# A change to a kernel

A Trainium2 kernel in raw Bass. Each change is traced through the code before it is run; then its result is given, and at the end why.

## The inputs

The reference program's inputs, by name, type and shape:

~~~text
x: float32 [3125, 256]
src: int32 [53125]
dst: int32 [53125]
edge_type_16: int32 [53125]
L0_gnn_Wf: float32 [16, 256, 256]
L0_gnn_Wb: float32 [16, 256, 256]
L0_gnn_loop_weight: float32 [256, 256]
L0_gnn_forward_bias: float32 [256]
L0_gnn_backward_bias: float32 [256]
L0_gnn_self_bias: float32 [256]
L0_mix_ln1_w: float32 [256]
L0_mix_ln1_b: float32 [256]
L0_mix_Wx: float32 [256, 256]
L0_mix_bx: float32 [256]
L0_mix_Wq: float32 [32, 32]
L0_mix_Wk: float32 [32, 32]
L0_mix_Wv: float32 [32, 32]
L0_mix_Wo: float32 [256, 256]
L0_mix_bo: float32 [256]
L0_mix_ln2_w: float32 [256]
L0_mix_ln2_b: float32 [256]
L0_mix_W1: float32 [1024, 256]
L0_mix_b1: float32 [1024]
L0_mix_W2: float32 [256, 1024]
L0_mix_b2: float32 [256]
L0_ffn_Wr: float32 [256, 8]
L0_ffn_br: float32 [8]
L0_ffn_ln_g: float32 [8, 256]
L0_ffn_ln_b: float32 [8, 256]
L0_ffn_W1: float32 [8, 256, 1024]
L0_ffn_b1: float32 [8, 1024]
L0_ffn_W2: float32 [8, 1024, 256]
L0_ffn_b2: float32 [8, 256]
~~~

## The kernel

This version passes the check below. Parts that the changes do not touch are left out, as marked.

~~~python
import concourse.bass as bass
from concourse import mybir
N, C, E, R = 3125, 256, 53125, 16
P = 128
NT = 25
NP = NT * P
EC = 416
KC, CW = 13, 32
QB, QW = 2, 16
NQ, QK, HW = EC // 8, CW // 8, 8
NG = EC // QW
GK = NT * KC
# ... lines 13 to 17 left out
TE = (P * EC + NT * (P - 1)) // P
# ... lines 19 to 24 left out
                            mybir.dt.float16)
ALU, ACT, AX = mybir.AluOpType, mybir.ActivationFunctionType, mybir.AxisListType
C_ID, C_IOTA, C_TRI, C_ONE, C_VALID = 0, 128, 256, 384, 512
C_TILE, C_PID, C_TOK = C_VALID + NT, C_VALID + NT + TE, C_VALID + NT + TE + 1
C_ROW = C_TOK + NT
C_N = C_ROW + 1
H_LT, H_PL, H_TILE = 0, LT * QB, LT * QB + P * QB
H_N = H_TILE + TE
def constants(np):
    c = np.zeros((P, C_N), np.float32)
    p = np.arange(P)
    c[:, C_ID:C_ID + P] = np.eye(P)
    c[:, C_IOTA:C_IOTA + P] = p[None, :]
    c[:, C_TRI:C_TRI + P] = p[:, None] < p[None, :]
    c[:, C_ONE:C_ONE + P] = 1.0
    rows = np.arange(NT)[None, :] * P + p[:, None]
    c[:, C_VALID:C_VALID + NT] = rows < N
    c[:, C_TILE:C_TILE + TE] = np.arange(TE)[None, :]
    c[:, C_PID] = np.where((p < 96) & (p % 32 < NX), p % 32, -1)
    c[:, C_ROW] = (p < 96) & (p % 32 == 0)
    c[:, C_TOK:C_TOK + NT] = rows
    return c
def half_constants(np):
    row = np.concatenate([np.repeat(np.arange(LT), QB), np.repeat(np.arange(P), QB), np.arange(TE)])
    return np.broadcast_to(row.astype(np.float16), (P, H_N))
class Engine:
    def __init__(self, e, ns, sem):
        self.e, self.ns, self.sem, self.n = e, ns, sem, 0
    def wait(self, sem, value):
        if value > 0:
            self.e.wait_ge(sem, value)
    def link(self, ins):
        ins.then_inc(self.sem, 1)
        self.n += 1
        self.e.wait_ge(self.sem, self.n)
    def mark(self, ins):
        ins.then_inc(self.sem, 1)
        self.n += 1
    def join(self):
        self.e.wait_ge(self.sem, self.n)
    def barrier(self, sem, n, parties=4):
        self.e.drain().then_inc(sem, 1)
        self.e.wait_ge(sem, parties * n)
    def loop(self, n, body, start=0):
        for i in range(start, n):
            body(i)
def build(nc, a, out):
    from contextlib import ExitStack
    ctx = ExitStack()
    ds = bass.ds
    def dram(name, rows, cols, dt=f32):
        return nc.dram_tensor(name, (rows, cols), dt, kind="Internal").ap()
    table = [dram("table_fwd", NP * R, C), dram("table_bwd", NP * R, C)]
    mixd = dram("mix_rows", NP, 2 * C)
    xTd = dram("x_transposed", NP, C)
    xtok = dram("ffn_tokens", NP, C)
    with ctx:
        def sb(name, cols, dt=f32, rows=P):
            return ctx.enter_context(nc.sbuf_tensor(name, [rows, cols], dt))
        nsem = [0]
        scope = []
        def sem(name, whole=False):
            nsem[0] += 1
            s_ = nc.alloc_semaphore(f"{name}_{nsem[0]}")
            if not whole:
                scope.append(s_)
            return s_
        def sems(name, n, whole=False):
            return [sem(f"{name}{i}", whole) for i in range(n)]
        def end_of_block():
            nc.clear_and_free_semaphores(list(scope))
            scope.clear()
            nc.all_engine_barrier()
        arena = sb("arena", 36232)
        X1 = sb("X1", NT * C)
        xn = sb("xn", NT * C)
        cst = sb("cst", C_N)
        work = sb("work", 3074)
        small = sb("small", 860)
        ps = [ctx.enter_context(nc.psum_tensor(f"bank{i}", [P, 512], f32)) for i in range(8)]
# ... lines 105 to 110 stand in the diff
        def sm(n, rows=P):
            so[0] += n
            return small[0:rows, so[0] - n:so[0]]
        st = sm(NT * 6)
        mean, rstd, mean2, rstd2 = sm(NT), sm(NT), sm(NT), sm(NT)
        v1, v2, v3 = sm(NT), sm(NT), sm(NT)
        winv, whas = sm(NT), sm(NT)
        lncol = sm(8)
        b1col = sm(8)
        kmT = sm(2)
        bxcol = sm(2)
        til, base, incl, gst = (sm(NT) for _ in range(4))
        kst, gtc, icol = sm(KC), sm(KC), sm(1)
        gsc = base[:, 0:KC]
        den = sm(2)
        rmax, rsum = sm(HEADS), sm(HEADS)
        brow = sb("brow", 512, bf16, 96)
        rows_o = sb("rows_o", C, bf16, 96)
        rows_2 = sb("rows_2", C, bf16, 96)
        row_sel = sb("row_sel", P, bf16, 96)
        lw = sb("lw", 512)
        kmax = sb("kmax", C)
        Pm = sb("Pm", 512)
        gmap_b = sb("gmap_bwd", TE, i32, 64)
        s_v, s_a = sem("dve", True), sem("act", True)
        V = Engine(None, nc.vector, s_v)
        A = Engine(None, nc.scalar, s_a)
        T = Engine(None, nc.tensor, None)
        G = Engine(None, nc.gpsimd, None)
        S = Engine(None, nc.sync, None)
        vec, act, pe = nc.vector, nc.scalar, nc.tensor
        def ts(out, in0, s1, op0, s2=None, op1=None):
            if op1 is None:
                return vec.tensor_scalar(out, in0, s1, None, op0)
            return vec.tensor_scalar(out, in0, s1, s2, op0, op1)
        def tile_stats(src, t):
            V.mark(vec.bn_stats(st[:, ds(t * 6, 6)], src[:, ds(t * C, C)]))
        def late_norm(a0, a1):
            q = st.rearrange("p (t s) -> p t s", s=6)[:, a0:a1, :]
            return (q[:, :, 1], q[:, :, 2], q[:, :, 4], q[:, :, 5],
                    *(x[:, a0:a1] for x in (mean, rstd, v1, v2, v3)))
        def late_variance(a0, a1):
            me, ve, mo, vo, m, r, x1, x2, x3 = late_norm(a0, a1)
            V.join()
            V.mark(vec.tensor_tensor(m, me, mo, ALU.add))
            V.mark(vec.tensor_tensor(x1, me, mo, ALU.subtract))
            V.link(vec.tensor_tensor(x2, ve, vo, ALU.add))
            V.mark(ts(m, m, 0.5, ALU.mult))
            V.mark(vec.tensor_tensor(x1, x1, x1, ALU.mult))
            V.link(ts(x2, x2, 1.0 / C, ALU.mult, EPS, ALU.add))
            vec.scalar_tensor_tensor(x1, x1, 0.25, x2, ALU.mult, ALU.add).then_inc(s_var, 1)
        def late_rest(a0, a1, i):
            me, ve, mo, vo, m, r, x1, x2, x3 = late_norm(a0, a1)
            V.e.wait_ge(s_root, i)
            V.link(vec.reciprocal(x2, x2))
            V.link(vec.tensor_tensor(x3, x2, x2, ALU.mult))
            V.link(vec.tensor_tensor(x3, x3, x1, ALU.mult))
            V.link(ts(x3, x3, -0.5, ALU.mult, 1.5, ALU.add))
            V.link(vec.tensor_tensor(r, x2, x3, ALU.mult))
            vec.scalar_tensor_tensor(m, m, -1.0, r, ALU.mult, ALU.mult).then_inc(s_nm, 1)
        def first_norm(a0, a1, i):
            V.join()
            q = st.rearrange("p (t s) -> p t s", s=6)[:, a0:a1, :]
            me, ve, mo, vo = q[:, :, 1], q[:, :, 2], q[:, :, 4], q[:, :, 5]
            m, v, d = mean[:, a0:a1], v1[:, a0:a1], v3[:, a0:a1]
            w_, r_, h_ = wp1[:, :, a0:a1], rp1[:, :, a0:a1], hp1[:, :, a0:a1]
            V.mark(vec.tensor_tensor(m, me, mo, ALU.add))
            V.mark(vec.tensor_tensor(d, me, mo, ALU.subtract))
            V.link(vec.tensor_tensor(v, ve, vo, ALU.add))
            V.mark(ts(m, m, 0.5, ALU.mult))
            V.mark(vec.tensor_tensor(d, d, d, ALU.mult))
            V.link(ts(v, v, 1.0 / C, ALU.mult))
            V.link(vec.scalar_tensor_tensor(v, d, 0.25, v, ALU.mult, ALU.add))
            V.link(ts(w_[:, 0, :], v, EPS, ALU.add))
            vec.scalar_tensor_tensor(w_[:, 1, :], w_[:, 0, :], EPS, v, ALU.mult, ALU.add).then_inc(s_var, 1)
            V.e.wait_ge(s_root, i)
            V.link(vec.reciprocal(r_, r_))
            V.link(vec.tensor_tensor(h_, r_, r_, ALU.mult))
            V.link(vec.tensor_tensor(h_, h_, w_, ALU.mult))
            V.link(ts(h_, h_, -0.5, ALU.mult, 1.5, ALU.add))
# ... lines 191 to 219 left out
        RING, OHS, GS = 32, 8, 16
        W = C + 1
# ... lines 222 to 335 left out
        def edge_places(d):
# ... lines 337 to 342 left out
            V.link(vec.scalar_tensor_tensor(incl, til, 1.0, iota[:, 0:NT], ALU.add, ALU.add))
# ... lines 344 to 358 left out
            V.link(vec.tensor_tensor(lb3, lb3, kst.unsqueeze(2).broadcast_to([P, KC, NT]), ALU.subtract))
# ... lines 360 to 364 left out
            V.link(vec.tensor_tensor(run_i.rearrange(n3, c=CW), run.rearrange(n3, c=CW),
                                     u_.unsqueeze(2).broadcast_to([P, GK, CW]), ALU.add))
# ... lines 367 to 402 left out
        def edge_onehots(d, g, step):
# ... lines 404 to 407 left out
            def columns(y, rows):
                return y.rearrange("p (b c) -> p b c", c=QB).unsqueeze(2).broadcast_to([P, w // QB, rows, QB])
            def numbers(y):
                return y.rearrange("p (l c) -> p l c", c=QB).unsqueeze(1).broadcast_to(
# ... lines 412 to 503 left out
                    chunk_mm(e, 0, q, 6 + kk % 2)
                if q % QK == 1 and 0 <= q // QK - 1 < KC:
                    chunk_T(e, 0, q // QK - 1, 3)
                if q % QK == 3 and 0 <= q // QK - 1 < KC:
                    slots_mm(e, 0, q // QK - 1)
        def late_sort_mm(e, s):
            if s in LATE:
                q = LATE[s]
                if q % QK == 0:
                    e.wait_ge(s_ft, KC + q // QK)
                chunk_mm(e, 1, q, 0)
            if s in LATE_T:
                chunk_T(e, 1, LATE_T[s], 0)
            if s in LATE_MM:
                slots_mm(e, 1, LATE_MM[s])
        def chunk_out(d, k, bank):
            kk = d * KC + k
            A.e.wait_ge(s_l1, QK * (kk + 1))
            A.wait(s_l1t, kk - 1)
            act.activation(sorts[d].L1C[kk % 2], ps[bank][:, 0:2 * LT], ACT.Copy).then_inc(s_l1c, 1)
        def chunk_T_out(d, k, bank):
            kk = d * KC + k
            A.e.wait_ge(s_l1t, kk + 1)
            A.wait(s_l2, kk - 1)
            act.activation(sorts[d].FT[kk % 2], ps[bank][0:LT, 0:2 * P], ACT.Copy).then_inc(s_ft, 1)
        def sort_copies(s):
            for q in halves(s):
                if q < NQ and q % QK == QK - 1:
                    chunk_out(0, q // QK, 6 + q // QK % 2)
                if q % QK == 1 and 0 <= q // QK - 1 < KC:
                    chunk_T_out(0, q // QK - 1, 3)
        def late_sort_copies(s):
            if s in LATE and LATE[s] % QK == QK - 1:
                chunk_out(1, LATE[s] // QK, 0)
            if s in LATE_T:
                chunk_T_out(1, LATE_T[s], 0)
        xT = [work[:, j * C:(j + 1) * C] for j in range(2)]
        zk = [work[:, 1024 + j * W:1024 + (j + 1) * W] for j in range(3)]
        zT = [work[:, 1795 + j * C:1795 + (j + 1) * C] for j in range(2)]
        kmb = work[:, 2307:2307 + C]
        dg = [work[:, 2563 + j * P:2563 + (j + 1) * P] for j in range(2)]
        s_xn, s_tp, s_xT, s_pj, s_po, s_lp, s_la = (sem(n) for n in
            ("xn_ready", "transposed", "transposes_out", "proj_mm", "proj_out", "loop_mm", "loop_added"))
        s_td = sems("table_dma", 4)
        s_xk, s_xl, s_xr = sems("xT_kept", 2), sems("xT_again", 2), sems("xT_for_loop", 2)
        s_var, s_root = sem("var"), sem("root")
        def evacuate(s):
            if s % 2 == 0:
                A.wait(s_td[s % 8 // 2], 16 * (s // 8))
            A.e.wait_ge(s_pj, s + 1)
            act.activation(ar(STG0 + s % 8 * 512, 512), ps[4 + s % 2][:, :], ACT.Copy).then_inc(s_po, 1)
        def project(d, s):
            t, c = s // 8, s % 8
            T.wait(s_po, s - 1)
            for k in range(2):
                last = pe.matmul(ps[4 + s % 2][:, :], xT[t % 2][:, k * P:(k + 1) * P],
                                 ar(W_off[d] + k * 4096 + c * 512, 512), start=(k == 0), stop=(k == 1))
            last.then_inc(s_pj, 1)
        tv = [tb.rearrange("(n r) c -> n (r c)", r=R) for tb in table]
        def store_banks(d, t, h):
            s = 8 * (d * NT + t) + 2 * h + 2
            S.e.wait_ge(s_po, s)
            S.e.dma_start(tv[d][ds(t * P, P), h * 1024:(h + 1) * 1024],
                          ar(STG0 + h * 1024, 1024)).then_inc(s_td[h], 16)
        def keep_xT(t):
            S.e.wait_ge(s_xT, t + 1)
            S.e.dma_start(xTd[t * P:(t + 1) * P, :], xT[t % 2]).then_inc(s_xk[t % 2], 16)
        def load_xT(n):
            S.e.wait_ge(s_pj, 8 * (n - 1))
            S.e.wait_ge(s_xk[n % 2], 16 * len(range(n % 2, min(n - 1, NT), 2)))
            if n > NT:
                S.e.wait_ge(s_xk[1 - n % 2], 16 * len(range(1 - n % 2, NT, 2)))
            t = n - NT
            S.e.dma_start(xT[n % 2], xTd[t * P:(t + 1) * P, :]).then_inc(s_xl[n % 2], 16)
        def loop_xT(t):
            S.e.wait_ge(s_pj, 2 * SLOTS)
            S.wait(s_lp, t - 1)
            S.e.dma_start(xT[t % 2], xTd[t * P:(t + 1) * P, :]).then_inc(s_xr[t % 2], 16)
        msg = [ar(R2 + j * W, W) for j in range(RING)]
        msg_ones = ar(R2, RING * W).rearrange("p (j w) -> p j w", w=W)[:, :, C]
# ... lines 584 to 590 stand in the diff
        def last_step(m):
            d, j = divmod(m, EC)
            return d * TE + min(j + DRIFT, TE - 1)
        def gather(e, m):
            d, j = divmod(m, EC)
            if GS <= j < RING:
                G.wait(s_sm, d * TE + j - GS + 1)
            elif m >= RING:
                G.wait(s_sm, last_step(m - RING) + 1)
            e.indirect_dma_start(msg[m % RING][:, 0:C], None, table[d], bass.IndirectOffsetOnAxis(
                ap=idx[d][:, j:j + 1], axis=0)).then_inc(s_ga[m % GS], 16)
        oh_all = ar(R2 + RING * W, OHS * P).rearrange("p (j c) -> p j c", c=P)
# ... lines 603 to 609 stand in the diff
            d, j = divmod(n, TE)
            if n == 0:
                load_places(0)
            if j < EC:
                m = d * EC + j
                e.wait_ge(s_ga[m % GS], 16 * (m // GS + 1))
            if n % 4 == 0:
                e.wait_ge(s_oh, n // 4 + 1)
            if n == WIDE:
                e.wait_ge(s_post, 2)
            if user[n] is not None:
                e.wait_ge(s_ac, user[n] + 1)
            pe.matmul(ps[sum_bank(n)][:, 0:W], oh[n % OHS], msg_all[:, ds(place.pop(n), W)],
                      start=True, stop=True).then_inc(s_sm, 1)
            if n % 4 == 1 and n + 3 < 2 * TE:
                load_places(n + 3)
        def sums(e, lo, hi):
            for n in range(lo, hi):
                sum_tile(e, n)
        column, place = {}, {}
        def load_places(n):
            t = n % TE
            _, at = nc.values_load_multi_w_load_instructions(
                placei[n // TE][0:1, t:t + 4], engines=(pe.engine,), min_val=0, max_val=(RING - 1) * W,
                skip_runtime_bounds_check_because="edge_places takes the tile modulo RING before it multiplies by W")
            place.update((n + i, v) for i, v in enumerate(at))
        def load_columns(n):
            t = n % TE
            _, at = nc.values_load_multi_w_load_instructions(
                gmapi[n // TE][0:1, t:t + 4], engines=(vec.engine,), min_val=0, max_val=(NT - 1) * W,
                skip_runtime_bounds_check_because="edge_places clamps the tile to NT - 1 before it multiplies by W")
            column.update((n + i, v) for i, v in enumerate(at))
        def add_sums(e, lo, hi):
            for n in range(lo, hi):
                d = n // TE
                if n == 0:
                    load_columns(0)
                e.wait_ge(s_sm, n + 1)
                V.wait(s_ac, n)
                to = acc[d][:, ds(column.pop(n), W)]
                vec.tensor_tensor(to, to, ps[sum_bank(n)][:, 0:W], ALU.add).then_inc(s_ac, 1)
                if n % 4 == 1 and n + 3 < 2 * TE:
                    load_columns(n + 3)
                if n % 4 == 3 and n + OHS - 3 < 2 * TE:
                    onehots(n + OHS - 3)
        LEFT = 24
        def forward_upto(s):
            return min(TE - LEFT, max(0, (s - 2) * (TE - LEFT) // (SLOTS - 4)))
        WIDE = forward_upto(SORTED + 1)
        def sum_bank(n):
            return NARROW[n % len(NARROW)] if n < WIDE else SEG[n % len(SEG)]
        latest, user = {}, []
        for n_ in range(2 * TE):
            user.append(latest.get(sum_bank(n_)))
            latest[sum_bank(n_)] = n_
        M1E, KME, M2E, MCE, M3E, M4E = (TE + n for n in (111, 123, 162, 169, 215, 220))
        def rows_upto(t):
            return TE - LEFT + 8 * t if t <= 3 else TE + (M1E - TE) * (t - 3) // (NT - 3)
        def keys_upto(t):
            return KME + (M2E - KME) * t // NT
        def attn_upto(t):
            return MCE + (M3E - MCE) * t // NT
        def mlp_step(k):
            paced = 16 * (NT // 2)
            fed = TE + EC - M4E
            return M4E + fed * min(k, paced) // paced + DRIFT * max(0, min(k - paced, 12)) // 12
        def mlp_upto(i):
            return mlp_step(16 * i)
        kq = [ar(SPARE + 512 * j, 512) for j in range(3)]
        KXT, M = ar(SPARE + 1536, C), ar(SPARE + 1792, 512)
        assert SPARE + 2304 <= 36232
        TMP = R1 + NT * W
        rb = [ar(R1 + NT * EC - 512 + j * C, C) for j in range(2)]
        kin = [ar(TMP + C * j, C) for j in range(4)]
        qin = [ar(TMP + 1024 + C * j, C) for j in range(4)]
        qT = [ar(TMP + 2048 + C * j, C) for j in range(2)]
        zb = [ar(TMP + 2560 + C * j, C) for j in range(2)]
        zbT = ar(TMP, 512)
        hT, z2T = ar(TMP, 8 * C), ar(TMP + 2048, 512)
        assert TMP + 3072 <= R1 + NT * EC - 512
# ... lines 690 to 706 left out
        def in_fours(eng, step, after=None, job=None):
# ... lines 708 to 716 left out
        def bin_positions(key, cols, bins, pos, sets, s_cnt, s_tot, bank):
            c_, t_, l_, b_, i_, end = (x[:, 0:bins] for x in (cnt, tot, til, base, incl, ends))
            views = []
            for g0, g1, hit, run in sets:
# ... lines 721 to 724 left out
                V.link(vec.tensor_tensor(h3, key.unsqueeze(1).broadcast_to(shape),
                                         iota[:, g0:g1].unsqueeze(2).broadcast_to(shape), ALU.is_equal))
# ... lines 727 to 742 left out
            for n, (g0, g1, h3, r3) in enumerate(views):
                V.link(vec.tensor_tensor(b_[:, g0 + 1:g1], b_[:, g0 + 1:g1], end[:, g0:g1 - 1], ALU.subtract))
                V.link(vec.tensor_tensor(r3, r3, b_[:, g0:g1].unsqueeze(2).broadcast_to([P, g1 - g0, cols]),
# ... lines 746 to 814 left out
        with nc.Block() as block:
# ... lines 816 to 870 left out
            def _(e):
# ... lines 872 to 884 left out
                for t in range(NT):
# ... lines 886 to 890 left out
                    if t == 2:
# ... lines 892 to 895 left out
                        e.dma_start(br, a["br"].broadcast_to([P, NX])).then_inc(s_w, 16)
# ... lines 897 to 916 left out
                for j, k in enumerate(("fwd_b", "bwd_b")):
                    e.dma_start(rb[j], a[k].broadcast_to([P, C])).then_inc(s_bi, 16)
# ... lines 919 to 936 left out
                e.wait_ge(s_bi, 32)
                e.wait_ge(s_ac, 2 * TE)
                e.wait_ge(s_ad, TURNS)
                w1 = a["W1"].rearrange("(x k p) h -> p x k h", k=2, p=P)
                rows_x = a["aux"].rearrange("(x p) c -> p x c", p=P)
                w2 = a["W2"].rearrange("(x p) f -> p x f", p=P)
                def output(x0, x1):
                    e.dma_start(ar(WE2 + x0 * 2048, (x1 - x0) * 2048).rearrange("p (x f) -> p x f", f=2048),
                                w2[:, x0:x1, :]).then_inc(s_wx, 16)
                output(4, NX)
                for a0, a1 in ROWS:
                    e.wait_ge(s_za, a1)
                    e.dma_start(xtok[a0 * P:a1 * P, :].rearrange("(t p) c -> p t c", p=P),
                                xn[:, a0 * C:a1 * C].rearrange("p (t c) -> p t c", c=C)).then_inc(s_xo, 16)
                e.wait_ge(s_xs, NT)
                output(0, 4)
                for t in range(0, NT, 5):
                    e.dma_start(out[t * P:(t + 5) * P, :].rearrange("(t p) c -> p t c", p=P),
                                X1[:, t * C:(t + 5) * C].rearrange("p (t c) -> p t c", c=C)).then_inc(s_od, 16)
                e.dma_start(out[NP:NP + P, :], X1[:, 0:C]).then_inc(s_od, 16)
                e.wait_ge(s_sl, 1)
                for u in range(UNITS):
                    x = e.value_load(gxi[0:1, first(u):first(u) + 1], min_val=0, max_val=NX - 1)
                    if u >= 4:
                        e.wait_ge(s_h7, products(u - 3))
                    elif u >= 2:
                        e.wait_ge(s_t7, u - 1)
                    if u >= AR:
                        e.wait_ge(s_o7, first(u - AR + 1))
                    e.dma_start(aux[u % AR].rearrange("p (x c) -> p x c", x=1), rows_x[:, ds(x, 1), :]).then_inc(
                        s_a7[u % AR], 16)
                    e.dma_start(w1b[u % 4].rearrange("p (x k h) -> p x k h", x=1, k=2),
                                w1[:, ds(x, 1), :, :]).then_inc(s_w1x[u % 4], 16)
                for j in range(4):
                    e.wait_ge(s_w1x[j], 16 * len(range(j, UNITS, 4)))
                e.wait_ge(s_wx, 2 * 16)
                e.wait_ge(s_od, 6 * 16)
                e.wait_ge(s_xo, 16 * len(ROWS))
                e.wait_ge(s_w, 3 * 16)
            @block.vector
            def _(e):
                V.e = e
                for m in (BD, BDk, BDv):
                    vec.memset(m, 0.0).then_inc(zbd, 1)
                e.wait_ge(ldx[0], 16)
                for t in range(*XG[0]):
                    tile_stats(X1, t)
                first_norm(0, 5, 1)
                for t in range(*XG[0]):
                    norm_apply(xn[:, ds(t * C, C)], t, X1, mean, rp1[:, 0, :]).then_inc(s_xn, 1)
                for j in range(1, 3):
                    e.wait_ge(ldx[j], 16)
                    for t in range(*XG[j]):
                        tile_stats(X1, t)
                first_norm(5, NT, 2)
                for t in range(5, NT):
                    norm_apply(xn[:, ds(t * C, C)], t, X1, mean, rp1[:, 0, :]).then_inc(s_xn, 1)
                second_norm()
                e.wait_ge(lde, 48)
                e.wait_ge(ldh, 16)
                edge_values(0)
                e.wait_ge(folded, 1)
                e.wait_ge(ldr, 3 * 16)
                V.mark(vec.tensor_copy(row_sel[:, :], cst[0:96, C_ROW:C_ROW + 1].broadcast_to([96, P])))
                for c in range(2):
                    V.mark(vec.tensor_copy(ar(WM0 + c * 768, 512), ps[1 + c][:, :]))
                V.mark(vec.tensor_copy(Pm[:, :], ps[6][:, :]))
                V.link(vec.tensor_copy(raw_rows[:, 0:512], ps[3][0:96, :]))
                e.sem_inc(s_pmo, 1)
                edge_counts(0)
                V.link(vec.tensor_tensor(raw_rows[:, 1024:1280], raw_rows[:, 1024:1280], raw_rows[:, 512:768],
                                         ALU.add))
                three_parts([(brow, 0, 512), (rows_o, 768, C), (rows_2, 1024, C)], raw_rows, part_rows)
                edge_places(0)
                for g in range(NG):
                    for step in range(4):
                        edge_onehots(0, g, step)
                edge_values(1)
                e.wait_ge(s_l1, NQ)
                edge_counts(1)
# ... lines 1017 to 1022 stand in the diff
                e.wait_ge(s_gmr, 2)
                e.wait_ge(s_zf, 1)
                e.wait_ge(ldh, 32)
                for s in range(SLOTS):
                    for g, step in LATE_OPS.get(s, ()):
                        edge_onehots(1, g, step)
                    if s == SORTED:
                        edge_slots(1)
                        for j in range(3):
                            V.link(vec.memset(zk[j][:, C:W], 1.0))
                    add_sums(e, forward_upto(s), forward_upto(s + 1))
                def loop_added(t):
                    x1 = X1[:, ds(t * C, C)]
                    e.wait_ge(s_lp, t + 1)
                    vec.scalar_tensor_tensor(x1, ps[1][:, 0:C], 2.0, x1, ALU.mult, ALU.add).then_inc(s_la, 1)
                def q_rest(t):
                    qv = kq[t % 3][:, C:2 * C].rearrange("p (h s) -> p h s", s=HD)
                    e.wait_ge(s_qe, t + 1)
                    V.link(vec.tensor_reduce(rsum, qv, AX.X, ALU.add))
                    V.link(vec.reciprocal(rsum, rsum))
                    vec.tensor_tensor(qv, qv, rsum.unsqueeze(2).broadcast_to([P, HEADS, HD]),
                                      ALU.mult).then_inc(s_mrow, 1)
                for t in range(NT):
                    kv = kq[t % 3][:, 0:C]
                    qv = kq[t % 3][:, C:2 * C].rearrange("p (h s) -> p h s", s=HD)
                    e.wait_ge(s_kqc, t + 1)
                    V.wait(s_kmx, t)
                    V.link(vec.tensor_reduce(rmax, qv, AX.X, ALU.max))
                    vec.tensor_tensor(kmax[:, :], kmax[:, :], kv, ALU.max).then_inc(s_kmx, 1)
                    vec.tensor_tensor(qv, qv, rmax.unsqueeze(2).broadcast_to([P, HEADS, HD]),
# ... lines 1053 to 1059 stand in the diff
                        add_sums(e, rows_upto(t) + 2, rows_upto(t + 1))
                    loop_added(t)
                e.wait_ge(s_xp, K1)
# ... lines 1063 to 1069 stand in the diff
                def k_less(t):
                    e.wait_ge(s_ki[t % 4], 16 * (t // 4 + 1))
                    vec.tensor_tensor(kin[t % 4], kin[t % 4], kmb, ALU.subtract).then_inc(s_ks, 1)
                k_less(0)
                k_less(1)
                q_rest(NT - 1)
                add_sums(e, M1E + 3, KME)
                V.mark(vec.memset(KXT, 0.0))
                for t in range(NT):
                    if t + 2 < NT:
                        k_less(t + 2)
                    add_sums(e, keys_upto(t), keys_upto(t + 1))
                e.wait_ge(s_km, NT)
                for c in range(2):
                    V.link(vec.reciprocal(den[:, c:c + 1], ps[4 + c][:, C:W]))
                    ts(zb[c], ps[4 + c][:, 0:C], den[:, c:c + 1], ALU.mult).then_inc(s_xv, 1)
                add_sums(e, M2E, M2E + 6)
                e.wait_ge(s_xp, T2)
                for c in range(2):
                    for j in range(4):
                        o = slice(j * HD, (j + 1) * HD)
                        oc = slice(c * P + j * HD, c * P + (j + 1) * HD)
                        ts(KXT[o, oc], ps[1][o, oc], bxcol[o, c:c + 1], ALU.add).then_inc(s_xv, 1)
                add_sums(e, M2E + 6, MCE)
                for t in range(NT):
                    e.wait_ge(s_at, t + 1)
                    x = xn[:, ds(t * C, C)]
                    vec.tensor_tensor(x, ps[4 + t % 2][:, 0:C], x, ALU.add).then_inc(s_h, 1)
                    if t < EARLY:
                        add_sums(e, attn_upto(t), attn_upto(t + 1))
                    e.wait_ge(s_h, t + 1)
                    tile_stats(xn, t)
                    if t == EARLY - 1:
                        late_variance(0, EARLY)
                    if t == EARLY:
                        late_rest(0, EARLY, 3)
                    if t == NT - 1:
                        late_variance(EARLY, NT)
                    if t >= EARLY:
                        add_sums(e, attn_upto(t), attn_upto(t + 1))
                late_rest(EARLY, NT, 4)
                add_sums(e, M3E, M4E)
                def degrees(d):
                    deg = acc[d].rearrange("p (t c) -> p t c", c=W)[:, :, C]
                    V.link(ts(winv, deg, 1.0, ALU.max))
                    V.link(vec.reciprocal(winv, winv))
                    V.link(ts(whas, deg, 1.0, ALU.min))
                def finish(d, ts_):
                    for t in ts_:
                        xt = X1[:, ds(t * C, C)]
                        V.mark(vec.scalar_tensor_tensor(xt, acc[d][:, ds(t * W, C)],
                                                        winv[:, ds(t, 1)], xt, ALU.mult, ALU.add))
                    V.join()
                    for t in ts_:
                        xt = X1[:, ds(t * C, C)]
                        V.mark(vec.scalar_tensor_tensor(xt, rb[d], whas[:, ds(t, 1)], xt, ALU.mult, ALU.add))
                    V.join()
                e.wait_ge(s_bi, 32)
                e.wait_ge(s_ac, TE)
                e.wait_ge(s_la, NT)
                degrees(0)
                for i in range(TURNS):
                    nu, mid = width(i), mlp_step(16 * i + 8)
                    add_sums(e, mlp_upto(i), mid)
                    finish(0, range(2 * i, 2 * i + nu))
                    add_sums(e, mid, mlp_upto(i + 1))
                    e.wait_ge(s_m2, 2 * i + nu)
                    pair = X1[:, ds(i * 2 * C, nu * C)]
                    V.link(vec.tensor_tensor(pair, pair, ps[1][:, 0:nu * C], ALU.add))
                    vec.tensor_tensor(pair, pair, xn[:, ds(i * 2 * C, nu * C)], ALU.add).then_inc(s_ad, 1)
                e.wait_ge(s_ac, 2 * TE)
                e.wait_ge(s_ad, TURNS)
                degrees(1)
                e.sem_inc(s_deg, 1)
                def token_stats():
                    sv = st.rearrange("p (t s) -> p t s", s=6)
                    me, ve, mo, vo = sv[:, :, 1], sv[:, :, 2], sv[:, :, 4], sv[:, :, 5]
                    V.link(vec.tensor_tensor(mean, me, mo, ALU.add))
                    V.link(ts(mean, mean, 0.5, ALU.mult))
                    V.link(vec.tensor_tensor(td, me, mo, ALU.subtract))
# ... lines 1150 to 1155 left out
                    V.link(vec.tensor_tensor(l23, spread(mean), csum.unsqueeze(1).broadcast_to([P, NT, NX]),
# ... lines 1157 to 1165 left out
                io = iota[:, 0:NX].unsqueeze(1).broadcast_to([P, NT, NX])
                def spread(v):
                    return v.unsqueeze(2).broadcast_to([P, NT, NX])
# ... lines 1169 to 1197 left out
                V.link(vec.tensor_tensor(lg3, lg3, br.unsqueeze(1).broadcast_to([P, NT, NX]), ALU.add))
# ... lines 1199 to 1208 left out
                vd2 = vd.unsqueeze(1).broadcast_to([P, 2, NT])
# ... lines 1210 to 1241 left out
                slots_ = cst[:, C_TILE:C_TILE + TX].unsqueeze(1).broadcast_to([P, NX, TX])
                def per_expert(x):
                    return x.unsqueeze(2).broadcast_to([P, NX, TX])
# ... lines 1245 to 1251 left out
                def expert_rows():
                    V.link(vec.tensor_tensor(gtmp, inv.unsqueeze(1).broadcast_to([P, NX, TX]), per_expert(ends_),
# ... lines 1254 to 1257 left out
                for j, c0, c1 in PIECES:
# ... lines 1259 to 1261 left out
                    V.link(vec.tensor_tensor(hit_, inv.unsqueeze(1).broadcast_to(shape),
                                             tile52[:, lo:hi].unsqueeze(2).broadcast_to(shape), ALU.is_equal))
                    V.link(vec.tensor_tensor(tok_, hit_, tokm[:, c0:c1].unsqueeze(2).broadcast_to(shape), ALU.mult))
                    vec.tensor_tensor(hit_, hit_, wgt[:, lo:hi].unsqueeze(2).broadcast_to(shape),
# ... lines 1266 to 1297 left out
            def _(e):
# ... lines 1299 to 1302 left out
                def fold_load(j):
# ... lines 1304 to 1318 left out
                    else:
                        k = ("self_b", "bo", "mb2")[j - 24]
                        e.dma_start(raw_rows[:, 512 + (j - 24) * C:512 + (j - 23) * C],
                                    a[k].broadcast_to([96, C])).then_inc(ldr, 16)
# ... lines 1323 to 1451 left out
                def distances(g):
                    for c in range(g * PG, (g + 1) * PG):
                        act.activation(ohr[:, c * P:(c + 1) * P], iota[:, 0:P], ACT.Square, scale=-1.0,
# ... lines 1455 to 1473 left out
            def _(e):
                T.e = e
                e.wait_ge(ld, 16)
                def folds():
# ... lines 1478 to 1483 left out
                    for m, bd in enumerate((BDk, BD)):
                        for c in range(2):
                            pe.matmul(ps[3][0:96, m * C + c * P:m * C + (c + 1) * P],
                                      bxcol[:, c:c + 1].broadcast_to([P, 96]), bd, start=True, stop=True)
# ... lines 1488 to 1542 left out
                for t in range(NT):
# ... lines 1544 to 1552 left out
                    sums(e, rows_upto(t), rows_upto(t) + 2)
                    loop_product(t)
                    sums(e, rows_upto(t) + 2, rows_upto(t + 1))
# ... lines 1556 to 1560 left out
                sums(e, M1E, M1E + 3)
# ... lines 1562 to 1566 left out
                sums(e, M1E + 3, KME)
# ... lines 1568 to 1728 left out
def kernel(**inputs):
# ... lines 1730 to 1737 left out
    arrays = {
# ... lines 1739 to 1753 left out
        "aux": np.concatenate([
            g["L0_ffn_ln_g"].reshape(NX, 2, P).transpose(0, 2, 1), g["L0_ffn_ln_b"].reshape(NX, 2, P).transpose(0, 2, 1),
            g["L0_ffn_b1"].reshape(NX, 8, P).transpose(0, 2, 1),
            np.broadcast_to(g["L0_ffn_b2"][:, None, :], (NX, P, C))], axis=2).reshape(NX * P, AUX),
# ... lines 1758 to 1765 left out
~~~

## The check

Each version is built for the chip and then run in the instruction-level simulator with its race detector on. The run must end, and the outputs must be finite and agree with the reference within bounds. A version can fail by a data race, a semaphore race, a deadlock, NaN or inf, wrong values, a read of memory that it has not written, or a refusal by the build. The simulator fills memory that was never written with NaN and refuses most reads of bytes that still belong to an earlier tile.

## Change 1, to the kernel above

~~~diff
--- before.py
+++ after.py
@@ -105,6 +105,7 @@
         ident, iota = cst[:, C_ID:C_ID + P], cst[:, C_IOTA:C_IOTA + P]
         tri, ones = cst[:, C_TRI:C_TRI + P], cst[:, C_ONE:C_ONE + P]
         pid = cst[:, C_TOK:C_TOK + 1]
+        iota_ps = ps[7][:, 0:P]
         def ar(off, n, rows=P):
             return arena[0:rows, off:off + n]
         so = [0]
@@ -584,7 +585,7 @@
         oh = [ar(R2 + RING * W + j * P, P) for j in range(OHS)]
         msg_all = ar(R2, RING * W)
         acc = [ar(ACCF, NT * W), ar(R1, NT * W)]
-        NARROW, SEG = (1, 6, 7), (2, 3, 6, 7)
+        NARROW, SEG = (1, 6), (2, 3, 6)
         s_ga = sems("gather", GS)
         s_oh, s_sm, s_ac, s_ones, s_zf, s_zb = (sem(n) for n in
             ("onehots", "segment_mm", "accumulated", "ones_set", "zero_forward", "zero_backward"))
@@ -603,7 +604,7 @@
         four = [P, 4, P]
         def onehots(n):
             b, c = n % OHS, n % TE
-            vec.tensor_tensor(oh_all[:, b:b + 4, :], iota.unsqueeze(1).broadcast_to(four),
+            vec.tensor_tensor(oh_all[:, b:b + 4, :], iota_ps.unsqueeze(1).broadcast_to(four),
                               loc[n // TE][:, c:c + 4].unsqueeze(2).broadcast_to(four),
                               ALU.is_equal).then_inc(s_oh, 1)
         def sum_tile(e, n):
@@ -1017,6 +1018,7 @@
                 edge_slots(0)
                 edge_places(1)
                 V.mark(vec.memset(kmax[:, :], -3.0e38))
+                V.link(vec.tensor_copy(iota_ps, iota))
                 e.wait_ge(s_pj, SLOTS)
                 for n in range(0, OHS, 4):
                     onehots(n)
@@ -1053,7 +1055,7 @@
                                       ALU.subtract).then_inc(s_q, 1)
                     if t == 3:
                         e.wait_ge(s_zb, 1)
-                    add_sums(e, rows_upto(t), rows_upto(t) + 2)
+                    add_sums(e, rows_upto(t), rows_upto(t) + (2 if t + 1 < NT else 3))
                     if t + 1 < NT:
                         if t > 0:
                             q_rest(t - 1)
@@ -1063,7 +1065,7 @@
                 V.link(vec.tensor_reduce(kmT, ps[0][:, 0:C].rearrange("p (c n) -> p c n", c=2), AX.X, ALU.max))
                 for c in range(2):
                     ts(dg[c], ident, kmT[:, c:c + 1], ALU.mult).then_inc(s_xv, 1)
-                add_sums(e, rows_upto(NT - 1) + 2, M1E + 3)
+                add_sums(e, rows_upto(NT - 1) + 3, M1E + 3)
                 q_rest(NT - 2)
                 e.wait_ge(s_xp, K3)
                 V.link(vec.tensor_copy(kmb, ps[1][:, 0:C]))
~~~

### Trace

1. Hunks in order.
- `iota_ps = ps[7][:, 0:P]`: a view of PSUM bank 7, 512 bytes per partition.
- `NARROW` becomes `(1, 6)` and `SEG` becomes `(2, 3, 6)`, which changes `sum_bank`, `user` and `latest`.
- `onehots` reads `iota_ps` as in0.
- A linked `tensor_copy(iota_ps, iota)` follows the `kmax` memset.
- At t = 24 the row loop adds 3 sums where it added 2.
- The next `add_sums` starts at `rows_upto(NT - 1) + 3`.

2. Operand legality. The copy writes fp32 (`ident, iota = cst...`, and `cst` is f32) to PSUM from VectorE. The Trainium skill's PSUM page allows 4-byte writes from VectorE. It also allows a VectorE instruction only one tensor input from PSUM. In `onehots` the second input is `loc`, and the `loc[n // TE]` tile was the partner of `iota` before. Its definition is left out. `add_sums` still reads just one PSUM operand. The view is 128 columns, inside one bank.

3. First read of `iota_ps`. The writer is `V.link(vec.tensor_copy(iota_ps, iota))`, then `e.wait_ge(s_pj, SLOTS)`, then `onehots(0)` and `onehots(4)`. `link` waits on `s_v` for the copy's own increment, so the same-engine read-after-write is covered. The earlier `V.mark` of `kmax` is counted in `self.n`, so the value is the right one.

4. Does anything still own bank 7 at the copy? The forward sort does `chunk_mm(e, 0, q, 6 + kk % 2)`, and ScalarE does `chunk_out(0, q // QK, 6 + q // QK % 2)`. With KC = 13 the last odd chunk is k = 11. `e.wait_ge(s_l1, NQ)` covers all 52 `chunk_mm` calls. The ScalarE read of k = 11 precedes its `s_l1c`, the FT copy and `slots_mm`. `edge_slots(0)` runs before the new copy, but its body is left out. It has to consume the result of all 13 chunks, which would order that read. The late sort uses bank 0: `chunk_mm(e, 1, q, 0)` and `chunk_T(e, 1, ..., 0)`.

5. Does anything overwrite bank 7 before the last `onehots`? TE = 56423 // 128 = 440, so 880 sums run. The old tuples both held 7, so sums took bank 7 through all of them; now no sum does. Printed uses in that span are banks 0, 1 and 4+; projection is `ps[4 + s % 2]`. Only VectorE reads bank 7, so no two-engine collision appears.

6. Bank reuse. `user[n]` is rebuilt from `sum_bank`, and PE waits `s_ac >= user[n] + 1`. For n = 2 the bank is 1 and user is 0, so the wait is 1. At `WIDE`, bank 6 keeps its last narrow user through `latest`; banks 2 and 3 keep the `s_post` wait. Data order holds; the question becomes deadlock, since PE may now lead by 3 sums in SEG and 2 in NARROW.

7. Row loop end. `M1E = TE + 111`; `rows_upto(24) = TE + 105`, `rows_upto(25) = TE + 111`. PE runs 107..110 (offsets from TE) before the K1 work. VectorE formerly added only to 106 before waiting for K1. With three banks, sum 110 needs addition 107, which would hang. The new count adds 107 before `loop_added(24)` and the K1 wait. Addition 107 needs sum 107, which PE issues after `loop_product(24)` and without needing addition 24 of the loop: the printed order is product, then sums. Closed.

8. Is 107 added twice or skipped? The first call ends at 108 exclusive and the next begins there. 547 % 4 = 3, so it also issues `onehots(552)` into slots 0..3, last read by sums 544..547; `s_sm >= 548` was just waited on. Closed.

9. After K1, sums 111..113 need additions 108..110. VectorE issues the `dg` increments and then those additions, so neither side closes a cycle.

10. Other phases. Middle row t = 12: PE needs at most additions already issued before `loop_added`, since VectorE adds all of `rows_upto(t+1)` first. Keys advance 39 in 25 steps and attention 46 in 25, at most 2 per step, within 3. In the forward slots 416 sums spread over `SLOTS - 4`; if `SLOTS` is 200 a slot takes up to 3 sums against 2 banks. VectorE finishes each earlier slot's additions before a later wait, so a hang needs a same-slot PE result placed after three sums, for instance in `edge_slots(1)` at `SORTED`. Those PE lines and the MLP interleave on PE are left out and cannot be settled.

11. Weighing. The riskiest new access is the bank 7 table; it is closed by the linked copy and by 7 leaving both tuples. The one printed wait that three banks would break is repaired by the +3. Residual risk is a hang in unprinted PE order in the narrow span or the MLP. The forecast is a pass.

Verdict before the run: it passes the check (chance of passing: 72 in 100).

### Result

The version passed the check. It also gave the right result on a Trainium2 chip.

## Why change 1 passed

A near version deadlocked:

~~~text
DeadlockException: Deadlock detected!
simulate(): machine quiescent with 20 timeline(s) still parked — deadlock:
  core 0 I-13332: parked on SemWait { wait: SyncWait { sync_type: semaphore, id: 185, ant_name: Some("mixer_products_86"), wait_mode: sem_ge_imm, wait_value: Some(1), wait_reg: None }, receive_overhead_ns: 7 }
  core 0 I-19804: parked on SemWait { wait: SyncWait { sync_type: semaphore, id: 196, ant_name: Some("k_minus_max_97"), wait_mode: sem_ge_imm, wait_value: Some(1), wait_reg: None }, receive_overhead_ns: 8 }
[cut]
~~~

From that version to this one:

~~~diff
--- before.py
+++ after.py
@@ -1056,5 +1056,5 @@
                     if t == 3:
                         e.wait_ge(s_zb, 1)
-                    add_sums(e, rows_upto(t), rows_upto(t) + 2)
+                    add_sums(e, rows_upto(t), rows_upto(t) + (2 if t + 1 < NT else 3))
                     if t + 1 < NT:
                         if t > 0:
@@ -1066,5 +1066,5 @@
                 for c in range(2):
                     ts(dg[c], ident, kmT[:, c:c + 1], ALU.mult).then_inc(s_xv, 1)
-                add_sums(e, rows_upto(NT - 1) + 2, M1E + 3)
+                add_sums(e, rows_upto(NT - 1) + 3, M1E + 3)
                 q_rest(NT - 2)
                 e.wait_ge(s_xp, K3)
~~~

The place most likely to break is the last row trip. With `SEG = (2, 3, 6)`, PE waits for the addition three sums earlier. At t = 24, `rows_upto(24)` is TE + 105 and `rows_upto(25)` is TE + 111, so PE issues 105 and 106, `loop_product`, then 107 to 110. Sum 110 needs addition 107. The line that supplies it is `add_sums(e, rows_upto(t), rows_upto(t) + (2 if t + 1 < NT else 3))`, before `e.wait_ge(s_xp, K1)`.

The near version added only 105 and 106 there. PE stood at sum 110, and its work for K1 likely lies in the left-out lines after the loop, so VectorE never passed K1. The message fits: a wait on `mixer_products_86` for 1 is likely VectorE's K1 wait, and `k_minus_max_97` is likely incremented by `k_less(0)`, further down the same VectorE stream. It does not name the engines. The original four banks made sum 110 need only addition 106.

The rule comes from the code: `user[n]` and the two issue orders. The table in bank 7 holds because both tuples drop 7 and `V.link(vec.tensor_copy(iota_ps, iota))` waits for its own completion. The chip run also gave the right result.

The trace in hindsight. Step 7 decided it: addition 107 must be issued before the K1 wait. Steps 8 and 9 close its neighbours: 547 % 4 = 3, `onehots(552)` fills slots 0 to 3, and sums 111 to 113 need additions 108 to 110, issued after K1. Step 4 relied on the left-out body of `edge_slots(0)`, step 2 on the unseen definition of `loc`, and step 10 left the narrow span and the MLP open. The simulator pass shows no hang or reported race there in that run; the chip run shows a right result.

To carry over. When a change takes a PSUM bank out of a rotation, recompute which earlier addition each sum waits for, and check at every wait on TensorE that VectorE has already issued the additions TensorE needs to reach the awaited instruction.
